# A change to a kernel

A Trainium2 kernel in raw Bass. Each change is traced through the code before it is run; then its result is given, and at the end why.

## The inputs

From the reference program:

~~~python
kernel_name = 'mk_adaln_ffn_d2_seqx_r4_a8d78d'
~~~

The reference program's inputs, by name, type and shape:

~~~text
x: float32 [8, 512, 256]
itok_B_0_3: int32 [8]
itok_B_0_8: int32 [8]
L0_cond_lora_A: float32 [4, 16, 256]
L0_cond_lora_B: float32 [4, 256, 16]
L0_cond_lang_embed: float32 [4, 256]
L0_ffn_clip_x: float32 [1]
L0_ffn_clip_down: float32 [1]
L0_ffn_w_gate: float32 [704, 256]
L0_ffn_w_up: float32 [704, 256]
L0_ffn_w_down: float32 [256, 704]
L1_cond_W1: float32 [10, 256, 64]
L1_cond_b1: float32 [10, 64]
L1_cond_W2: float32 [10, 64, 256]
L1_cond_b2: float32 [10, 256]
L1_cond_gamma: float32 [10, 256]
L1_cond_beta: float32 [10, 256]
L1_ffn_Wr: float32 [256, 9]
L1_ffn_Wg: float32 [9, 256, 704]
L1_ffn_Wu: float32 [9, 256, 704]
L1_ffn_Wd: float32 [9, 704, 256]
~~~

## The kernel

This version passes the check below. Parts that the changes do not touch are left out, as marked.

~~~python
from contextlib import ExitStack
import concourse.bass as bass
from concourse import mybir
P = 128
T = 4096
H = 256
I = 704
NB = 8
E = 9
REG = T + P
TILES = T * 2 // P + E - 1
DUMMY = E * REG
ROWS = DUMMY + P
PAY = 260
EC = E + 1
EW = 4 * I + 6 * H
MAGIC = 12582912.0
ALU = mybir.AluOpType
ACT = mybir.ActivationFunctionType
F32 = mybir.dt.float32
BF16 = mybir.dt.bfloat16
I32 = mybir.dt.int32
F16 = mybir.dt.float16
AX = mybir.AxisListType.X
AXY = mybir.AxisListType.XY
RMAX = bass.bass_isa.ReduceOp.max
CW = [P] * 5 + [I - 5 * P]
PW = [2 * I, 2 * I, 6 * H]
EXPO = 0x7F800000
SLOT = 6 * H
SOLO = 5
AHEAD = 6
def build_program(nc, xT, id0, id1, loraA, loraB, emb, clips, wg, wu, wd, W1, b1, W2, b2, gam, bet,
                  LT, Wr, Wg, Wu, Wd, out):
    ctx = ExitStack()
    with ctx:
        Xs = nc.dram_tensor("rows", (ROWS, PAY), F32, kind="Internal").ap()
        big = ctx.enter_context(nc.sbuf_tensor("big", [P, E * EW], F32))
        small = ctx.enter_context(nc.sbuf_tensor("small", [P, 14000], F32))
        ps = ctx.enter_context(nc.psum_tensor("ps", [P, 8, 512], F32))
# ... lines 41 to 43 left out
        def carve(base, at, shape, dt=F32):
            n = 1
            for s in shape:
                n *= s
            words = n if dt not in (BF16, F16) else (n + 1) // 2
            v = base[:, at[0]:at[0] + words]
            at[0] += words
            if dt != F32:
                v = v.bitcast(dt)
            if dt in (BF16, F16):
                v = v[:, 0:n]
            if len(shape) == 2:
                v = v.rearrange("p (a b) -> p a b", a=shape[0])
            if len(shape) == 3:
                v = v.rearrange("p (a b c) -> p a b c", a=shape[0], b=shape[1])
            return v
        a = [0]
        ident = carve(small, a, [P])
        onesf = carve(small, a, [P])
        identb = carve(small, a, [P], BF16)
        tri = carve(small, a, [P], BF16)
        onesb = carve(small, a, [P], BF16)
        D4 = carve(small, a, [4, E])
        RB = carve(small, a, [E])
# ... lines 68 to 87 left out
        SD = carve(small, a, [2])
        wd_at = a[0]
        wdT = carve(small, a, [6, H], BF16)
        WrS = carve(small, a, [2, E])
        padT = carve(small, a, [PAY])
# ... lines 93 to 102 left out
        spread = carve(small, a, [P])
        identh = carve(small, a, [P], F16)
        row5 = carve(small, a, [1])
        baseI = carve(small, a, [E], I32)
        common = a[0] = a[0] + -a[0] % 8
        a = [common]
        a[0] += 2048
        xin = carve(big, [3456], [NB, 2, 512])
        AT = carve(small, a, [NB, 32])
        BT = carve(big, [1400], [NB, H])
        embS = carve(small, a, [NB, 2])
        tT = carve(small, a, [2, 512])
        xq = carve(small, a, [2, 1024], BF16)
        wgT = carve(small, a, [2, 6 * P], BF16)
        wuT = carve(small, a, [2, 6 * P], BF16)
        sgb = carve(small, a, [4, 512])
        ub = carve(small, a, [2, 512])
        stages_end = a[0]
        assert a[0] <= 14000, a
        a = [common]
        W1S = carve(small, a, [3, P])
        b1S = carve(small, a, [3, 1])
        W2S = carve(small, a, [3, 2 * (P + EC)])
        gS = carve(small, a, [3, H])
        bS = carve(small, a, [3, H])
        a7 = [7 * EW]
        hq = carve(big, a7, [2, 6, 256], BF16)
        x1 = carve(big, a7, [3, 512])
        x1T = carve(big, a7, [2, 2, 256])
        assert a7[0] <= 8 * EW
        hT1 = carve(small, a, [2, 256])
        sqj = carve(small, a, [2, H], BF16)
        yl = carve(small, a, [2, 2, EC])
        ssq = carve(small, a, [2, 2])
        vpe = carve(small, a, [2, 2])
        rstd = carve(small, a, [2, 2])
        pay_at = a[0]
        pay = [carve(small, a, [4, PAY]) for _ in range(4)]
        Lg, Eq, L2, pos = [carve(small, a, [4, E]) for _ in range(4)]
        ohF = carve(small, a, [8 * E])
        df = carve(small, a, [4])
# ... lines 144 to 147 left out
        OH = carve(small, a, [2, 36], BF16)
# ... lines 149 to 152 left out
        TG = carve(small, a, [NB, P + 2 * EC])
# ... lines 154 to 161 left out
        GT, BW = [carve(big, al, [NB, 2, E]) for _ in range(2)]
# ... lines 163 to 165 left out
        GE = carve(small, a, [TILES, E])
        GA = carve(small, a, [TILES, E])
# ... lines 168 to 172 left out
        U = [carve(small, a, [TILES]) for _ in range(3)]
# ... lines 174 to 189 left out
        xse = [carve(big, eb, [PAY]) for _ in range(5)]
        xhe = [carve(big, eb, [2, H], F16) for _ in range(2)]
        xsTe = [carve(big, eb, [4, P], F16) for _ in range(2)]
        hide = [carve(big, eb, [I]) for _ in range(2)]
        hhe = [carve(big, eb, [2 * I], F16) for _ in range(3)]
        yw_e = [carve(big, eb, [H]) for _ in range(3)]
        wte = [carve(big, eb, [4]) for _ in range(9)]
        toke = [carve(big, eb, [1], I32) for _ in range(9)]
        hce = [carve(big, eb, [4]) for _ in range(4)]
        assert eb[0] <= 7 * EW + 1536
        def early(first, later):
            return lambda t: (first if t < SOLO else later)[t % len(later)]
        hB = bigf[:, 0:8 * 3072].rearrange("p (b c n) -> p b c n", b=8, c=6)
        cT = bigf[:, 8 * 3072:8 * 3072 + 8192].rearrange("p (b c) -> p b c", b=8)
        stage = bigf[:, 8 * EW:8 * EW + 4352]
        stg = stage[:, 0:1536].rearrange("p (c n) -> p c n", c=6)
        stu = stage[:, 1536:3072].rearrange("p (c n) -> p c n", c=6)
        std = bigf[:, 32768:32768 + 1408].rearrange("p (c n) -> p c n", c=2)
        qg = stage[:, 3072:3072 + 768].bitcast(BF16).rearrange("p (c n) -> p c n", c=6)
        qd = stage[:, 0:704].bitcast(BF16).rearrange("p (c n) -> p c n", c=2)
        names = ("const edge ids wg wu wr wd clip gb lt pad baseI par rgp xbp wt pt pc gu pd px hd ad rk htopp xp gate up dn "
                 "tT cT wev sig xm sil ub w2g hy hu x1 relu sq bsc ex w2s hsum hhi xhi sg ha hhi2 "
                 "wq mx rg sc cs xb xq prod prodp hmx dg one hq x1T yl vpe g rstd id aff lgt rt df oh place pos route "
                 "pm perm first tb rowI slotF offI turnI oneof U hsc hcp lo xlo xsT hid hsc2 hlo2 yw wc w "
                 "pad0 pad1 add0 add1 xk0 xk1 xst0 xst1 xst2 par0 par1 par2 hT0 hT1 hT2 xs0 xs1 xs2 xs3 xs4 "
                 "hl0 hl1 hl2 hl3").split()
        names += [f"in{b}" for b in range(NB)] + [f"hp{n}" for n in range(AHEAD)]
        names += [f"sc{b}{t}" for b in range(4) for t in range(4)]
        S = {n: ctx.enter_context(nc.semaphore("s_" + n)) for n in names}
        class Once:
            def __init__(self, e):
                self.e, self.seen, self.n = e, {}, {}
            def wait_ge(self, name, value):
                if value > self.seen.get(name, 0):
                    self.seen[name] = value
                    self.e.wait_ge(S[name], value)
            def up(self, name):
                self.n[name] = self.n.get(name, 0) + 1
                return self.n[name]
        POOL_NEG, POOL_PAD, POOL_ID, POOL_IDH, POOL_TG = 6, 17, 18, 19, 22
        WQ = (11, 22, 29)
        KX, KH = 5, 10
        RG_GT, RG_ALL = 4, 7
        XB_SPREAD, XB_WS, XB_UN = 3, 8, 11
        EARLY = 2
        def use(s, ring):
            return s // ring + 1
        def hq_after(s):
            return 2 * (s + 1) if s < EARLY else EARLY + s + 1
        def in_after(n):
            k, j = divmod(n, 3)
            if n < AHEAD:
                return f"hp{n}", (16, 16, 48)[j]
            return (f"hl{j}", (16, 16, 48)[j] * (k - 1)) if k < E - 1 else ("hl3", (16, 32, 80)[j])
        def sc_after(n):
            return 11 * (n // 3) + 4 * (n % 3) + 3
        def last_piece(t, j):
            return 3 * max(k for k in range(E) if -(-16 * k // 3) <= t) + j
        def prod_after(n):
            return ("prod" if n % 2 else "prodp"), n // 2 + 1
# ... lines 250 to 255 left out
        def pieces(t):
            return [n for n, at_ in begin.items() if at_ == t]
        def col(v, n):
            return v[:, n:n + 1]
        def slot_in(n):
            k, j = divmod(n, 3)
            o = 3 * EW + n * SLOT if n < AHEAD else 8 * EW + sum(PW[:j])
            return raw8[:, 0:PW[j]] if k == E - 1 else bigf[:, o:o + PW[j]]
        def halves_out(n):
            k, j = divmod(n, 3)
            w = PW[j] // 2
            o = k * EW + j * I
            hi, lo = bigf[:, o:o + w], bigf[:, o + EW // 2:o + EW // 2 + w]
            return hi.bitcast(F16), lo.bitcast(F16)
        def top(n):
            return ps[:, 7 if n < 3 else 5, 0:1]
        def factor(t, j):
            return U[j][:, t:t + 1] if t >= SOLO else col(wunx if j < 2 else wun, j)
        def channels(v):
            return v.rearrange("p (a n) -> p a n", a=2)[:, :, 0:P]
        def halves(v):
            return v.rearrange("p (a n) -> p a n", a=2)
        def psY(s, t):
            return ps[:, 2 + 2 * (s % 2) + t, :]
        def psC(s, t):
            return channels(psY(s, t)[:, 0:2 * (P + EC)])
        def hB_of(s):
            return hB[:, s // 2, :, 256 * (s % 2):256 * (s % 2) + 256]
        def gate_cols(k):
            return TG[:, :, 0:EC] if k else TG[:, :, EC + P:]
        def per_batch(v):
            return v.rearrange("p (b n) -> p b n", b=NB)
        def bc(v):
            return v.rearrange("p (t a) -> p t a", a=1).to_broadcast([P, 4, E])
        def bc9(v, inner):
            return v.rearrange("p (a n) -> p a n", a=1).to_broadcast([P, E, E]) if inner else v.rearrange(
                "p (n a) -> p n a", a=1).to_broadcast([P, E, E])
        psb = [ps[:, 6 + k, :].bitcast(BF16) for k in range(2)]
        psx = ps[:, 4, :].bitcast(F16)
        oh1, oh2 = [ohF[:, 36 * k:36 * k + 36].rearrange("p (t n) -> p t n", t=4) for k in range(2)]
# ... lines 296 to 304 left out
        ST = 16
# ... lines 306 to 308 left out
        def _(e):
            w = Once(e)
            def load_x(b):
                e.dma_start(xin[:, b], xT[:, :, 512 * b:512 * b + 512].rearrange("c p n -> p c n")).then_inc(S[f"in{b}"], 16)
            def load_lora(b):
                w.wait_ge("ids", 32)
                v = e.value_load(ids[0:1, b:b + 1], min_val=0, max_val=3)
                s = S[f"in{b}"]
                e.dma_start(AT[:, b:b + 1, :], loraA[bass.ds(v, 1)].rearrange("a p k -> p a k")).then_inc(s, 16)
                e.dma_start(BT[0:16, b:b + 1, :], loraB[bass.ds(v, 1)].rearrange("a r d -> r a d")).then_inc(s, 16)
                e.dma_start(embS[:, b:b + 1, :], emb[bass.ds(v, 1)].rearrange("a p k -> p a k")).then_inc(s, 16)
            def load_w(s, dst, src):
                e.dma_start(dst[:, 0:5, :], src[0:640].rearrange("(c p) h -> p c h", p=P)).then_inc(s, 16)
                e.dma_start(dst[0:64, 5, :], src[640:704]).then_inc(s, 16)
            def first_stage_done():
                w.wait_ge("pc", NB)
                w.wait_ge("tT", NB)
                w.wait_ge("cT", NB)
            def load_l1(b):
                if b < 3:
                    first_stage_done()
                w.wait_ge("aff", 2 * b - 4)
                v = e.value_load(ids[0:1, 8 + b:9 + b], min_val=0, max_val=9)
                r, s = b % 3, S[f"par{b % 3}"]
                e.dma_start(W1S[:, r:r + 1, :], W1[bass.ds(v, 1)].rearrange("a p k -> p a k")).then_inc(s, 16)
                e.dma_start(b1S[0:64, r:r + 1, :], b1[bass.ds(v, 1)].rearrange("a p k -> p a k")).then_inc(s, 16)
                e.dma_start(channels(W2S[0:64, r, :]), W2[bass.ds(v, 1)].rearrange("a p (c k) -> p (a c) k", c=2)).then_inc(s, 16)
                e.dma_start(channels(W2S[64:65, r, :]), b2[bass.ds(v, 1)].rearrange("a (c k) -> a c k", c=2)).then_inc(s, 16)
                e.dma_start(gS[:, r, :], gam[bass.ds(v, 1)].partition_broadcast(P)).then_inc(s, 16)
                e.dma_start(bS[:, r, :], bet[bass.ds(v, 1)].partition_broadcast(P)).then_inc(s, 16)
            def load_xk(s):
                if s < 2:
                    first_stage_done()
                w.wait_ge("x1T", s - 1)
                e.dma_start(xk[:, s % 2, :].rearrange("p (c n) -> p c n", c=2),
                            xT[:, :, 256 * s:256 * s + 256].rearrange("c p n -> p c n")).then_inc(S[f"xk{s % 2}"], 16)
            def store_x1(s):
                w.wait_ge("x1", s + 1)
                e.dma_start(out[256 * s:256 * s + 256, :].rearrange("(t p) n -> p t n", p=P),
                            x1[:, s % 3, :].rearrange("p (t n) -> p t n", t=2)).then_inc(S[f"xst{s % 3}"], 16)
            ranked = {}
            def wait_scattered(b):
                for t in range(4):
                    w.wait_ge(f"sc{b % 4}{t}", 32 * use(b, 4))
            def wait_rows():
                w.wait_ge("pad", 32)
                w.wait_ge("pad0", 80)
                w.wait_ge("pad1", 64)
                for b in range(last - 3, last + 1):
                    wait_scattered(b)
            def load_piece(n):
                k, j = divmod(n, 3)
                w.wait_ge("perm", 1)
                if n < AHEAD:
                    w.wait_ge("hq", hq_after(ST - 1))
                elif k < E - 1:
                    w.wait_ge("lo", n - 2 if n >= AHEAD + 3 else 0)
# ... lines 366 to 368 left out
                if k not in ranked:
                    ranked[k] = e.value_load(permI[0:1, k:k + 1], min_val=0, max_val=E - 1)
                x_, v, s = bass.ds(ranked[k], 1), slot_in(n), S[in_after(n)[0]]
                if j < 2:
                    e.dma_start(v, (Wg, Wu)[j][x_].rearrange("a p n -> p (a n)")).then_inc(s, 16)
# ... lines 374 to 378 left out
            def load_rows(t):
                if t < SOLO:
                    w.wait_ge("first", 1)
                    w.wait_ge("hq", hq_after(ST - 1))
                    w.wait_ge("pd", ST)
                    lb = 4 if t == 0 else 5
# ... lines 385 to 392 left out
                v = e.value_load(rowI[0:1, t:t + 1], min_val=0, max_val=DUMMY)
                e.dma_start(xs_(t), Xs[bass.ds(v, P), :]).then_inc(S[f"xs{t % 5}"], 16)
            def turn_hid(t):
                w.wait_ge("hhi2", t + 1)
                w.wait_ge("hlo2", t + 1)
                w.wait_ge("dn", t - 2)
                if t >= SOLO:
                    w.wait_ge("oneof", 1)
                e.dma_start_transpose(out=hTE_(t), in_=hh_(t)).then_inc(S[f"hT{t % 3}"], 16)
# ... lines 402 to 421 left out
            for r, v in enumerate((gam, bet)):
                e.dma_start(gb[0:80, r, :], v.rearrange("a (u n) -> (a u) n", n=32)).then_inc(S["gb"], 16)
            w.wait_ge("const", POOL_PAD)
            e.dma_start(out[T:T + P, :], padT[:, 0:H]).then_inc(S["pad"], 16)
            e.dma_start(Xs[DUMMY:DUMMY + P, :], padT).then_inc(S["pad"], 16)
# ... lines 427 to 447 left out
            for x in range(E):
                v = e.value_load(baseI[0:1, x:x + 1], min_val=0, max_val=DUMMY - P)
                e.dma_start(Xs[bass.ds(v, P), :], padT).then_inc(S[f"pad{x % 2}"], 16)
            for t in range(TILES + 3):
                for n in pieces(t - 3):
# ... lines 453 to 470 left out
            for s in range(ST - 3, ST):
                w.wait_ge(f"xst{s % 3}", 16 * use(s, 3))
            w.wait_ge("pad", 32)
            w.wait_ge("pad0", 80)
            w.wait_ge("pad1", 64)
        @block.tensor
        def _(e):
            w = Once(e)
            off = {}
            def project(b):
                w.wait_ge(f"in{b}", 64)
                w.wait_ge("tT", b - 1)
                e.matmul(ps[0:16, b % 2, :], AT[:, b, 0:16], xin[:, b, 0, :], start=True, stop=False)
                e.matmul(ps[0:16, b % 2, :], AT[:, b, 16:32], xin[:, b, 1, :], start=False, stop=True).then_inc(S["pt"], 1)
            def turn(j):
                w.wait_ge("wq", WQ[j])
                w.wait_ge("const", POOL_ID)
                w.wait_ge("wev", j)
                for k in range(2):
                    for c in range(6):
                        n = CW[c]
                        if j < 2:
                            o, i_, d = psb[k][:, P * c:P * c + n], qg[0:n, c, P * k:P * k + P], identb[0:n, 0:n]
                        else:
                            o, i_, d = psb[k][0:n, P * c:P * c + P], qd[:, k, P * c:P * c + n], identb
                        m = e.transpose(o, i_, d)
                m.then_inc(S["wt"], 1)
            def expand(b):
                w.wait_ge("tT", b + 1)
                w.wait_ge(f"in{b}", 64)
                w.wait_ge("cT", b - 1)
                for k in range(2):
                    m = e.matmul(ps[:, 2 + 2 * (b % 2) + k, :], BT[0:16, b, P * k:P * k + P], tT[0:16, b % 2, :], start=True, stop=True)
                m.then_inc(S["pc"], 1)
            def across(sc_value):
                w.wait_ge("sc", sc_value)
                w.wait_ge("const", POOL_PAD)
                w.wait_ge("wev", 3)
                e.matmul(ps[:, 7, 0:P], onesf, spread, start=True, stop=True).then_inc(S["par"], 1)
            def rank(b):
                oh = OH[:, b % 2, :]
                w.wait_ge("oh", b + 1)
                w.wait_ge("pos", b)
                w.wait_ge("xb", XB_UN)
                for t in range(5):
                    o = 9 * t if t < 4 else 64
                    for u in range(min(t + 1, 4)):
                        m = e.matmul(ps[:, 6, 128 + o:128 + o + 9], tri if u == t else onesb, oh[:, 9 * u:9 * u + 9],
                                     start=(u == 0), stop=(u == min(t, 3)))
                m.then_inc(S["rk"], 1)
            def logits_and_rows(s):
                b = s // 2
                w.wait_ge("x1T", s + 1)
                w.wait_ge("sq", s - 1)
                w.wait_ge("rg", RG_ALL)
                w.wait_ge("const", POOL_TG)
                w.wait_ge("xb", XB_UN)
                for t in range(2):
                    for k in range(2):
                        m = e.matmul(psY(s, t)[:, P * k:P * k + P + EC], x1T[:, s % 2, k, P * t:P * t + P],
                                     TG[:, b, 0:P + EC] if k else TG[:, b, EC:2 * EC + P],
                                     start=(k == 0), stop=True, skip_group_check=True)
                m.then_inc(S["px"], 1)
            def adapter_in(s):
                b = s // 2
                w.wait_ge("x1T", s + 1)
                w.wait_ge(f"par{b % 3}", 96 * use(b, 3))
                w.wait_ge("relu", s)
                for k in range(2):
                    m = e.matmul(ps[0:64, 7, 0:256], W1S[:, b % 3, 64 * k:64 * k + 64], x1T[:, s % 2, k, :], start=(k == 0), stop=(k == 1))
                m.then_inc(S["hd"], 1)
            def dense_down(s):
                w.wait_ge("sc", KH)
                w.wait_ge("sil", 6 * NB)
                w.wait_ge("hq", hq_after(s))
                w.wait_ge("x1T", s - 1)
                for k in range(2):
                    for c in range(6):
                        n = CW[c]
                        m = e.matmul(ps[:, s % 2, 256 * k:256 * k + 256], wdT[0:n, c, P * k:P * k + P], hq[0:n, s % 2, c, :],
                                     start=(c == 0), stop=(c == 5))
                m.then_inc(S["pd"], 1)
            def adapter_out(s):
                b = s // 2
                w.wait_ge("relu", s + 1)
                w.wait_ge("x1", s + 1)
                w.wait_ge("one", 1)
                w.wait_ge(f"par{b % 3}", 96 * use(b, 3))
                w.wait_ge("w2s", b + 1)
                for t in range(2):
                    m = e.matmul(psY(s, t)[:, 0:H + EC], hT1[0:65, s % 2, P * t:P * t + P], W2S[0:65, b % 3, 0:H + EC],
                                 start=False, stop=True, skip_group_check=True)
                m.then_inc(S["ad"], 1)
            def piece_top(n):
                w.wait_ge("hsum", 2 * n + 2)
                if n == 0:
                    w.wait_ge("relu", ST)
                else:
                    w.wait_ge("hsc", sc_after(n - 1))
                if n == 3:
                    w.wait_ge("sq", ST)
                e.matmul(top(n), onesb, col(wsb, n), start=True, stop=True).then_inc(S["htopp"], 1)
            def turn_rows(t):
                w.wait_ge("xlo", t + 1)
                w.wait_ge("xhi", t + 1)
                w.wait_ge("const", POOL_IDH)
                w.wait_ge("xsT", t)
                w.wait_ge("sq", ST)
                for k in range(4):
                    m = e.transpose(psx[:, P * k:P * k + P], xh_(t)[:, k // 2, P * (k % 2):P * (k % 2) + P], identh)
                m.then_inc(S["xp"], 1)
            def converted(t, j):
                w.wait_ge("hhi", last_piece(t, j) + 1)
                w.wait_ge("lo", last_piece(t, j) + 1)
            def proj(t, j):
# ... lines 586 to 590 left out
                if t == 0:
                    w.wait_ge("x1T", ST)
                    w.wait_ge("sq", ST - 1)
                    w.wait_ge("relu", ST)
                converted(t, j)
                o = off[t] if t >= SOLO else 0
                for h in range(2):
                    for n, (k, xp, wp) in enumerate([(k, *c) for k in range(2) for c in ((0, 0), (0, 1), (1, 0))]):
                        m = e.matmul(ps[:, 2 * j + h, 0:352], xsT_(t)[:, 2 * xp + k, :],
                                     bigh[:, bass.ds(o + wp * EW + (2 * j + k) * I + 352 * h, 352)], start=(n == 0), stop=(n == 5))
                m.then_inc(S[("gate", "up")[j]], 1)
            def down(t):
                w.wait_ge(f"hT{t % 3}", 16 * use(t, 3))
                w.wait_ge("yw", t)
                converted(t, 2)
                o = off[t] if t >= SOLO else 0
                terms = [(P, 5, 1, 5)] + [(P, *x) for c in range(5) for x in ((c, 0, c), (c, 1, c), (6 + c, 0, c))] + [(64, 5, 0, 5)]
                for n, (rows, hc_, wp, c) in enumerate(terms):
                    m = e.matmul(ps[:, 7, 0:H], hTE_(t)[0:rows, hc_, :], bigh[0:rows, bass.ds(o + wp * EW + 4 * I + H * c, H)],
                                 start=(n == 0), stop=(n == len(terms) - 1))
                m.then_inc(S["dn"], 1)
# ... lines 612 to 631 left out
            e.matmul(ps[:, 6, 256:336], onesf[0:80, :], spread[0:80, 0:80], start=True, stop=True).then_inc(S["xbp"], 1)
            w.wait_ge("edge", 2)
            w.wait_ge("rg", RG_ALL)
            w.wait_ge("xb", XB_UN)
# ... lines 636 to 686 left out
        def _(e):
            w = Once(e)
            def evac_t(b):
                w.wait_ge("pt", b + 1)
                w.wait_ge("pc", b - 1)
                e.activation(tT[0:16, b % 2, :], ps[0:16, b % 2, :], ACT.Copy).then_inc(S["tT"], 1)
            def evac_c(b):
                w.wait_ge("pc", b + 1)
                w.wait_ge(f"in{b}", 64)
                for k in range(2):
                    m = e.activation(cT[:, b, 512 * k:512 * k + 512], ps[:, 2 + 2 * (b % 2) + k, :], ACT.Identity, bias=embS[:, b, k:k + 1])
                m.then_inc(S["cT"], 1)
            def evac_w(j):
                w.wait_ge("wt", j + 1)
                for k in range(2):
                    if j < 2:
                        m = e.activation((wgT, wuT)[j][:, k, 0:I], psb[k][:, 0:I], ACT.Copy)
                    else:
                        e.activation(wdT[:, 0:5, P * k:P * k + P], psb[k][:, 0:640].rearrange("p (c n) -> p c n", c=5), ACT.Copy)
                        m = e.activation(wdT[0:64, 5, P * k:P * k + P], psb[k][0:64, 640:768], ACT.Copy)
                m.then_inc(S["wev"], 1)
            def quantise_x(b):
                w.wait_ge("sc", KX)
                w.wait_ge("cT", b + 1)
                e.activation(cT[:, b, :], cT[:, b, :], ACT.Copy, bias=MAGIC, scale=sc[:, 1:2]).then_inc(S["xm"], 1)
            def squares(s):
                r = s % 2
                w.wait_ge("g", s + 1)
                w.wait_ge("vpe", s - 1)
                w.wait_ge("sq", s)
                for t in range(2):
                    m = e.activation(halves(sqj[:, t, :]), psC(s, t), ACT.Square, bias=yl[:, r, t, E:EC], accum_out=ssq[:, r, t:t + 1])
                m.then_inc(S["sq"], 1)
            def shift_h(s):
                w.wait_ge("sc", KH)
                e.activation(hB_of(s), hB_of(s), ACT.Copy, bias=MAGIC, scale=sc[:, 3:4]).then_inc(S["hy"], 1)
            def floor_h(s):
                w.wait_ge("hy", s + 1)
                w.wait_ge("pd", s - 1)
                w.wait_ge("const", POOL_NEG)
                w.wait_ge("gu", 6 * NB)
                e.activation(hq[:, s % 2], hB_of(s), ACT.Relu, bias=negm).then_inc(S["hu"], 1)
            def evac_x1(s):
                o = 2 + 2 * (s % 2)
                w.wait_ge("px", s + 1)
                w.wait_ge(f"xst{s % 3}", 16 * (s // 3))
                e.activation(x1[:, s % 3, :].rearrange("p (t a n) -> p t a n", t=2, a=2),
                             ps[:, o:o + 2, 0:2 * (P + EC)].rearrange("p t (a n) -> p t a n", a=2)[:, :, :, 0:P], ACT.Copy).then_inc(S["x1"], 1)
            def relu(s):
                b = s // 2
                w.wait_ge("hd", s + 1)
                w.wait_ge(f"par{b % 3}", 96 * use(b, 3))
                w.wait_ge("ad", s - 1)
                e.activation(hT1[0:64, s % 2, :], ps[0:64, 7, 0:256], ACT.Relu, bias=b1S[0:64, b % 3, :]).then_inc(S["relu"], 1)
            def adapter_gate(b):
                w.wait_ge(f"par{b % 3}", 96 * use(b, 3))
                w.wait_ge("w2g", 1)
                w.wait_ge("ad", 2 * b - 4)
                e.activation(W2S[0:65, b % 3, P:P + EC], W2G[0:65, EC * b:EC * b + EC], ACT.Copy).then_inc(S["w2s"], 1)
            def scale_beta(b):
                w.wait_ge(f"par{b % 3}", 96 * use(b, 3))
                w.wait_ge("xb", XB_UN)
                e.activation(bS[:, b % 3, :], bS[:, b % 3, :], ACT.Copy, scale=xsc[:, 3:4]).then_inc(S["bsc"], 1)
            def second_weight(b):
                w.wait_ge("df", b + 1)
                w.wait_ge("route", b)
                e.activation(exd, df, ACT.Exp, scale=xsc[:, 4:5]).then_inc(S["ex"], 1)
            def piece_sum(n):
                w.wait_ge(*in_after(n))
                if n == 0:
                    w.wait_ge("hq", hq_after(ST - 1))
                if n >= 9:
                    w.wait_ge("lo", AHEAD)
                e.activation(halves_out(n)[0], slot_in(n), ACT.Square, accum_out=col(wsum, n)).then_inc(S["hsum"], 1)
                w.wait_ge("hsum", 2 * n + 1)
                e.activation(col(wsb, n), col(wsum, n), ACT.Copy).then_inc(S["hsum"], 1)
            def piece_hi(n):
                w.wait_ge("hsc", sc_after(n))
                e.activation(halves_out(n)[0], slot_in(n), ACT.Copy, scale=col(wsc, n)).then_inc(S["hhi"], 1)
            def x_hi(t):
                w.wait_ge(f"xs{t % 5}", 16 * use(t, 5))
                w.wait_ge("xp", t - 1)
                e.activation(xh_(t)[:, 0, :], xs_(t)[:, 0:H], ACT.Copy).then_inc(S["xhi"], 1)
            def silu(t):
                w.wait_ge("gate", t + 1)
                if t >= SOLO:
                    w.wait_ge("U", last_piece(t, 0) + 1)
                else:
                    w.wait_ge("hsc", sc_after(0) + 1)
                w.wait_ge("hlo2", t - 1)
                e.activation(hid_(t).rearrange("p (a n) -> p a n", a=2), ps[:, 0:2, 0:352], ACT.Silu, scale=factor(t, 0)).then_inc(S["sg"], 1)
            def h_bound(t):
                w.wait_ge("hid", t + 1)
                w.wait_ge(f"hT{t % 3}", 16 * (t // 3))
                w.wait_ge("w", t - 3)
                e.activation(hh_(t)[:, 0:I], hid_(t), ACT.Abs, accum_out=hc_of(t)[:, 0:1]).then_inc(S["ha"], 1)
            def h_hi(t):
                w.wait_ge("hsc2", 3 * t + 3)
                e.activation(hh_(t)[:, 0:I], hid_(t), ACT.Copy, scale=hc_of(t)[:, 2:3]).then_inc(S["hhi2"], 1)
# ... lines 786 to 798 left out
            e.activation(sig, cl, ACT.Sigmoid).then_inc(S["sig"], 1)
            w.wait_ge("const", POOL_PAD)
            e.activation(first_silu[:, 0:1], pcol, ACT.Silu)
            quantise_x(0)
# ... lines 803 to 859 left out
        def _(e):
            w = Once(e)
            placed = {}
            def quantise_w(j):
                st, sem, n, qb = ((stg, "wg", 6, qg), (stu, "wu", 6, qg), (std, "wd", 2, qd))[j]
                w.wait_ge(sem, 16 if j == 2 else 32)
                w.wait_ge("edge", 4)
                e.tensor_reduce(swg[:, j, 0:n], st, AX, ALU.max, apply_absolute_value=True).then_inc(S["wq"], 1)
                w.wait_ge("wq", w.up("wq"))
                e.tensor_scalar(swg[:, j, 0:n], swg[:, j, 0:n], 1.0 / 127.0, None, ALU.mult).then_inc(S["wq"], 1)
                w.wait_ge("wq", w.up("wq"))
                e.reciprocal(rwg[:, j, 0:n], swg[:, j, 0:n]).then_inc(S["wq"], 1)
                w.wait_ge("wq", w.up("wq"))
                for c in range(n):
                    e.tensor_scalar(st[:, c, :], st[:, c, :], rwg[:, j, c:c + 1], MAGIC, ALU.mult, ALU.add).then_inc(S["wq"], 1)
                    m = w.up("wq")
                w.wait_ge("wq", m)
                e.tensor_scalar(st, st, MAGIC + 127.0, MAGIC - 128.0, ALU.min, ALU.max).then_inc(S["wq"], 1)
                w.wait_ge("wq", w.up("wq"))
                w.wait_ge("wt", j)
                e.tensor_scalar(qb, st, MAGIC, None, ALU.subtract).then_inc(S["wq"], 1)
                assert w.up("wq") == WQ[j]
            def largest_c(b):
                w.wait_ge("cT", b + 1)
                e.tensor_reduce(mx[:, b:b + 1], cT[:, b, :], AX, ALU.max, apply_absolute_value=True).then_inc(S["mx"], 1)
            def scale(at_, parts, n):
                e.tensor_reduce(sc[:, at_:at_ + 1], parts, AX, ALU.max).then_inc(S["sc"], 1)
                w.wait_ge("sc", w.up("sc"))
                w.wait_ge("const", POOL_ID)
                e.tensor_scalar(spread, ident, sc[:, at_:at_ + 1], None, ALU.mult).then_inc(S["sc"], 1)
                w.up("sc")
# ... lines 891 to 898 left out
            def clip_x(b):
                w.wait_ge("xm", b + 1)
                w.wait_ge("gu", 6 * (b - 1))
                e.tensor_scalar(xq[:, b % 2, :], cT[:, b, :], MAGIC + 127.0, MAGIC, ALU.min, ALU.subtract).then_inc(S["xq"], 1)
                w.wait_ge("xq", 2 * b + 1)
                e.tensor_scalar(xq[:, b % 2, :], xq[:, b % 2, :], -128.0, None, ALU.max).then_inc(S["xq"], 1)
            def top_of_pair(p):
                w.wait_ge(*prod_after(2 * p))
                w.wait_ge(*prod_after(2 * p + 1))
                e.tensor_reduce(hmx[:, p:p + 1], hB[:, p // 3, 2 * (p % 3):2 * (p % 3) + 2], AXY, ALU.max,
                                apply_absolute_value=True).then_inc(S["hmx"], 1)
            def residual(s):
                w.wait_ge("pd", s + 1)
                w.wait_ge("dg", 1)
                w.wait_ge(f"xk{s % 2}", 16 * use(s, 2))
                w.wait_ge("hd", s - 1)
                for k in range(2):
                    m = e.scalar_tensor_tensor(x1T[:, s % 2, k, :], ps[:, s % 2, 256 * k:256 * k + 256], SD[:, k:k + 1],
                                               xk[:, s % 2, 256 * k:256 * k + 256], ALU.mult, ALU.add)
                m.then_inc(S["x1T"], 1)
            def clip_h(s):
                if s < EARLY:
                    w.wait_ge("hy", s + 1)
                    w.wait_ge("gu", 6 * NB)
                    e.tensor_scalar(hq[:, s % 2], hB_of(s), MAGIC + 127.0, MAGIC, ALU.min, ALU.subtract).then_inc(S["hq"], 1)
                    w.wait_ge("hq", 2 * s + 1)
                    e.tensor_scalar(hq[:, s % 2], hq[:, s % 2], -128.0, None, ALU.max).then_inc(S["hq"], 1)
                else:
                    w.wait_ge("hu", s - EARLY + 1)
                    e.tensor_scalar(hq[:, s % 2], hq[:, s % 2], 255.0, -128.0, ALU.min, ALU.add).then_inc(S["hq"], 1)
            def variance(s):
                r = s % 2
                w.wait_ge("sq", s + 1)
                w.wait_ge("xb", XB_UN)
                w.wait_ge("rstd", s - 1)
                e.tensor_scalar(vpe[:, r, :], ssq[:, r, :], eps2[:, 0:1], eps2[:, 1:2], ALU.mult, ALU.add).then_inc(S["vpe"], 1)
            def positions(b):
                w.wait_ge("rk", b + 1)
                w.wait_ge("const", POOL_PAD)
                w.wait_ge("route", b)
                e.tensor_tensor(pos, ps[:, 6, 128:164].rearrange("p (t n) -> p t n", t=4),
                                base.rearrange("p (a n) -> p a n", a=1).to_broadcast([P, 4, E]), ALU.add).then_inc(S["place"], 1)
                w.wait_ge("place", b + 1)
                e.tensor_tensor(base, ps[:, 6, 192:201], base, ALU.add).then_inc(S["pos"], 1)
# ... lines 943 to 957 left out
            def logits(s):
                b, r = s // 2, s % 2
                w.wait_ge("rstd", s + 1)
                w.wait_ge("xb", XB_WS)
                if b:
                    w.wait_ge("rt", placed["L2"])
                for t in range(2):
                    m = e.scalar_tensor_tensor(Lg[:, 2 * r + t, :], yl[:, r, t, 0:E], rstd[:, r, t:t + 1], bWr[:, E * b:E * b + E], ALU.mult, ALU.add)
                m.then_inc(S["lgt"], 1)
            def affine(s):
                b, r = s // 2, s % 2
                pv = pay[b % 4][:, 2 * r:2 * r + 2, :]
                w.wait_ge("rstd", s + 1)
                w.wait_ge("g", s + 1)
                w.wait_ge("bsc", b + 1)
                for t in range(2):
                    m = e.scalar_tensor_tensor(pv[:, t, 0:H], pv[:, t, 0:H], rstd[:, r, t:t + 1], bS[:, b % 3, :], ALU.mult, ALU.add)
                m.then_inc(S["aff"], 1)
# ... lines 976 to 1044 left out
            def first_tiles():
                e.tensor_scalar(row5, perm[:, 0:1], float(REG), None, ALU.mult).then_inc(S["pm"], 1)
                w.wait_ge("pm", w.up("pm"))
                e.tensor_scalar(rowF[:, 0:SOLO], io72[:, 0:SOLO], 128.0, row5, ALU.mult, ALU.add).then_inc(S["pm"], 1)
                w.wait_ge("pm", w.up("pm"))
                e.tensor_copy(rowI[:, 0:SOLO], rowF[:, 0:SOLO])
                e.tensor_scalar(slotF[:, 0:SOLO], rowF[:, 0:SOLO], pcol, None, ALU.add).then_inc(S["first"], 1)
            def piece_scale(n):
                un = col(wun, n)
                w.wait_ge("htopp", n + 1)
                e.tensor_scalar(un.bitcast(I32), top(n).bitcast(I32), 1, EXPO, ALU.logical_shift_right, ALU.bitwise_and).then_inc(S["hsc"], 1)
                w.wait_ge("hsc", w.up("hsc"))
                e.tensor_scalar(un, un, 2.0 ** -113, 2.0 ** 49, ALU.max, ALU.mult).then_inc(S["hsc"], 1)
                w.wait_ge("hsc", w.up("hsc"))
                e.reciprocal(col(wsc, n), un).then_inc(S["hsc"], 1)
                assert w.up("hsc") == sc_after(n)
                if n % 3 < 2:
                    e.tensor_scalar(col(wunx, n), un, xsc[:, 4:5], None, ALU.mult).then_inc(S["hsc"], 1)
                    w.up("hsc")
            def piece_lo(n, part):
                pw = PW[n % 3]
                hi, lo = halves_out(n)
                a_, b_ = pw * part[0] // 2, pw * (part[-1] + 1) // 2
                w.wait_ge("hhi", n + 1)
                m = e.scalar_tensor_tensor(lo[:, a_:b_], slot_in(n)[:, a_:b_], col(wsc, n), hi[:, a_:b_], ALU.mult, ALU.subtract)
                if part[-1] == 1 and n % 3 == 2:
                    m.then_inc(S["hcp"], 1)
                    w.wait_ge("hcp", w.up("hcp"))
                    e.tensor_copy(lo[64:128, 5 * H:6 * H], hi[64:128, 5 * H:6 * H]).then_inc(S["lo"], 1)
                elif part[-1] == 1:
                    m.then_inc(S["lo"], 1)
            def unscale(n):
                k, j = divmod(n, 3)
                src = col(wun if j == 2 else wunx, n)
                t0 = -(-16 * k // 3)
                w.wait_ge("hsc", sc_after(n) + (j < 2))
                w.wait_ge("U", n - 2)
                w.wait_ge("oneof", 1)
                e.scalar_tensor_tensor(U[j][:, t0:TILES], one_of[:, t0:TILES, k], src, U[j][:, t0:TILES], ALU.mult, ALU.add).then_inc(S["U"], 1)
# ... lines 1084 to 1136 left out
            def table_scales():
                e.tensor_scalar(one_of[:, :, 0:1], GE[:, :, 0:1], -1.0, 1.0, ALU.mult, ALU.add)
                e.tensor_tensor(one_of[:, :, 1:E - 1], GE[:, :, 0:E - 2], GE[:, :, 1:E - 1], ALU.subtract)
                e.tensor_copy(one_of[:, :, E - 1], GE[:, :, E - 2])
                e.memset(small[:, u_at:u_at + 3 * TILES], 0.0).then_inc(S["oneof"], 1)
                for n in range(3):
                    unscale(n)
            def x_lo(t):
                w.wait_ge("xhi", t + 1)
                w.wait_ge("xp", t - 1)
                e.tensor_tensor(xh_(t)[:, 1, :], xs_(t)[:, 0:H], xh_(t)[:, 0, :], ALU.subtract).then_inc(S["xlo"], 1)
            def evac_rows(t):
                w.wait_ge("xp", t + 1)
                w.wait_ge("up", t - 1)
                e.tensor_copy(xsT_(t), psx[:, 0:4 * P].rearrange("p (k n) -> p k n", k=4)).then_inc(S["xsT"], 1)
            def unscaled(t, j):
                if t >= SOLO:
                    w.wait_ge("U", last_piece(t, j) + 1)
                else:
                    w.wait_ge("hsc", sc_after(j) + (j < 2))
            def times(t):
                v = hid_(t).rearrange("p (a n) -> p a n", a=2)
                w.wait_ge("sg", t + 1)
                w.wait_ge("up", t + 1)
                unscaled(t, 1)
                e.scalar_tensor_tensor(v, ps[:, 2:4, 0:352], factor(t, 1), v, ALU.mult, ALU.mult).then_inc(S["hid"], 1)
            def h_scale(t):
                c = hc_of(t)
                w.wait_ge("ha", t + 1)
                w.wait_ge("w", t - 3)
                e.tensor_scalar(c[:, 1:2].bitcast(I32), c[:, 0:1].bitcast(I32), EXPO, None, ALU.bitwise_and).then_inc(S["hsc2"], 1)
                w.wait_ge("hsc2", 3 * t + 1)
                e.tensor_scalar(c[:, 1:2], c[:, 1:2], 2.0 ** -100, 2.0 ** -14, ALU.max, ALU.mult).then_inc(S["hsc2"], 1)
                w.wait_ge("hsc2", 3 * t + 2)
                e.reciprocal(c[:, 2:3], c[:, 1:2]).then_inc(S["hsc2"], 1)
            def h_lo(t):
                w.wait_ge("hhi2", t + 1)
                w.wait_ge(f"hT{t % 3}", 16 * (t // 3))
                for o, a_, b_ in ((I, 5 * P, I), (6 * P, 0, 5 * P)):
                    m = e.scalar_tensor_tensor(hh_(t)[:, o:o + b_ - a_], hid_(t)[:, a_:b_], hc_of(t)[:, 2:3], hh_(t)[:, a_:b_], ALU.mult, ALU.subtract)
                m.then_inc(S["hlo2"], 1)
            def finish(t):
                w.wait_ge("w", t + 1)
                w.wait_ge("dn", t + 1)
                if t >= 3:
                    w.wait_ge(f"add{(t - 3) % 2}", 16 * use(t - 3, 2))
                unscaled(t, 2)
                e.tensor_scalar(yw_(t), ps[:, 7, 0:H], wt_(t)[:, 3:4], factor(t, 2), ALU.mult, ALU.mult).then_inc(S["yw"], 1)
            for z in (wgT, wuT):
                e.memset(z[:, :, I:6 * P], 0.0).then_inc(S["edge"], 1)
            e.memset(stg[64:128, 5, :], 1.0).then_inc(S["edge"], 1)
            e.memset(stu[64:128, 5, :], 1.0).then_inc(S["edge"], 1)
            quantise_w(0)
            quantise_w(1)
            largest_c(0)
            for i in range(2, NB + 1):
                if i == 4:
                    quantise_w(2)
                largest_c(i - 1)
            w.wait_ge("wr", 16)
            w.wait_ge("lt", 128)
            for k in range(2):
                wr_ = WrS[:, k:k + 1, :].to_broadcast([P, NB, E])
                for to, at_ in ((GT, 130), (BW, 132)):
                    e.tensor_tensor(to[:, :, k, :], wr_, LTs[:, :, at_ + k:at_ + k + 1].to_broadcast([P, NB, E]), ALU.mult).then_inc(S["rg"], 1)
            w.wait_ge("mx", NB)
            scale(0, mx, 0)
            w.wait_ge("sc", KX)
            for j in range(2):
                e.tensor_scalar(cs[:, j, :], swg[:, j, :], sc[:, 0:1], None, ALU.mult).then_inc(S["cs"], 1)
            w.wait_ge("rgp", 1)
            e.tensor_copy(bWr, ps[:, 5, 0:NB * E]).then_inc(S["rg"], 1)
            w.wait_ge("const", POOL_TG)
            for k in range(2):
                e.scalar_tensor_tensor(gate_cols(k)[:, :, 0:E], per_batch(ps[:, 6, 0:NB * E]), -1.0 / H, GT[:, :, k, :], ALU.mult, ALU.add).then_inc(S["rg"], 1)
# ... lines 1212 to 1328 left out
        def _(e):
            w = Once(e)
            loose = dict(channel_multiplier=0, allow_small_or_imprecise_dtypes=True)
            def products(n):
                b, c = divmod(n, 6)
                w.wait_ge("ub", n // 2 + 1)
                w.wait_ge("sil", n + 1)
                e.tensor_tensor(hB[:, b, c, :], ub[:, (n // 2) % 2, :], sgb[:, n % 4, :], ALU.mult).then_inc(S["prodp"], 1)
            def power(s):
                r = s % 2
                w.wait_ge("vpe", s + 1)
                w.wait_ge("aff", s - 1)
                w.wait_ge("lgt", s - 1)
                e.tensor_tensor(rstd[:, r, :], vpe[:, r, :], mhalf, ALU.pow).then_inc(S["rstd"], 1)
            def tokens(s):
                b, r = s // 2, s % 2
                w.wait_ge("sc", KH)
                w.wait_ge("gu", 6 * NB)
                w.wait_ge("sil", 6 * NB)
                for t in range(4):
                    w.wait_ge(f"sc{b % 4}{t}", 32 * (b // 4))
                e.iota(pay[b % 4][:, 2 * r:2 * r + 2, 259:260].bitcast(I32), [[P, 2], [0, 1]], base=256 * s, channel_multiplier=1).then_inc(S["id"], 1)
            def scatter(b, half):
                w.wait_ge("route", b + 1)
                w.wait_ge("aff", 2 * b + half + 1)
                w.wait_ge("id", 2 * b + half + 1)
                for t in range(2 * half, 2 * half + 2):
                    for k in range(2):
                        e.indirect_dma_start(out=Xs[:, :], out_offset=bass.IndirectOffsetOnAxis(ap=posI[b % 4][:, k, t:t + 1], axis=0),
                                             in_=pay[b % 4][:, t, :], in_offset=None).then_inc(S[f"sc{b % 4}{t}"], 16)
            def side(t):
                x_, w_ = xs_(t), wt_(t)
                w.wait_ge(f"xs{t % 5}", 16 * use(t, 5))
                if t >= 9:
                    w.wait_ge(f"add{(t - 9) % 2}", 16 * use(t - 9, 2))
                e.tensor_copy(tok_(t), x_[:, 259:260].bitcast(I32)).then_inc(S["wc"], 1)
                w.wait_ge("yw", t - 8)
                w.wait_ge("first" if t < SOLO else "slotF", 1)
                e.tensor_scalar(w_[:, 0:1], x_[:, 258:259], slotF[:, t:t + 1], 1.0, ALU.is_equal, ALU.subtract).then_inc(S["wc"], 1)
                w.wait_ge("wc", 4 * t + 2)
                e.tensor_scalar(w_[:, 1:2], w_[:, 0:1], x_[:, 257:258], None, ALU.mult).then_inc(S["wc"], 1)
                e.tensor_scalar(w_[:, 2:3], w_[:, 0:1], 1.0, x_[:, 256:257], ALU.add, ALU.mult).then_inc(S["wc"], 1)
            def weigh(t):
                w_ = wt_(t)
                w.wait_ge("wc", 4 * t + 4)
                w.wait_ge("hsc2", 3 * t + 3)
                e.tensor_scalar(w_[:, 3:4], w_[:, 2:3], w_[:, 1:2], hc_of(t)[:, 1:2], ALU.subtract, ALU.mult).then_inc(S["w"], 1)
            def add_rows(t):
# ... lines 1377 to 1389 left out
                elif t >= 2:
                    w.wait_ge(f"add{t % 2}", 16 * use(t - 2, 2))
                e.indirect_dma_start(out=out[:, :], out_offset=bass.IndirectOffsetOnAxis(ap=tok_(t), axis=0),
                                     in_=yw_(t), in_offset=None, compute_op=ALU.add).then_inc(S[f"add{t % 2}"], 16)
            e.memset(ident, 0.0).then_inc(S["const"], 1)
# ... lines 1395 to 1399 left out
            e.memset(padT, 0.0).then_inc(S["const"], 1)
            w.wait_ge("const", 7)
            e.affine_select(out=ident, in_=ident, compare_op=ALU.not_equal, fill=1.0, base=0, pattern=[[-1, P]],
                            channel_multiplier=1).then_inc(S["const"], 1)
            e.affine_select(out=tri, in_=tri, compare_op=ALU.is_ge, fill=1.0, base=0, pattern=[[-1, P]],
                            channel_multiplier=1).then_inc(S["const"], 1)
            e.iota(D4, [[0, 4], [-1, E]], base=E, **loose).then_inc(S["const"], 1)
            e.iota(RB, [[REG, E]], base=0, **loose).then_inc(S["const"], 1)
            e.iota(base, [[REG, E]], base=0, **loose).then_inc(S["const"], 1)
            e.iota(io9, [[1, E]], base=0, **loose).then_inc(S["const"], 1)
            e.memset(perm[:, E:E + 1], float(E)).then_inc(S["const"], 1)
            e.iota(io72, [[1, TILES]], base=0, **loose).then_inc(S["const"], 1)
            e.iota(pcol, [[0, 1]], base=0, channel_multiplier=1, allow_small_or_imprecise_dtypes=True).then_inc(S["const"], 1)
            e.iota(padT[:, 259:260].bitcast(I32), [[0, 1]], base=T, channel_multiplier=1).then_inc(S["const"], 1)
            w.wait_ge("const", POOL_PAD)
            e.tensor_copy(identb, ident).then_inc(S["const"], 1)
            e.tensor_copy(identh, ident).then_inc(S["const"], 1)
            e.tensor_copy(TG[:, :, EC:EC + P], ident.rearrange("p (a n) -> p a n", a=1).to_broadcast([P, NB, P])).then_inc(S["const"], 1)
            e.memset(TG[:, :, E:EC], -1.0 / H).then_inc(S["const"], 1)
            e.memset(TG[:, :, EC + P + E:], -1.0 / H).then_inc(S["const"], 1)
            w.wait_ge("ids", 32)
            w.wait_ge("wq", WQ[2])
            for b in range(NB):
                v = e.value_load(ids[0:1, 8 + b:9 + b], min_val=0, max_val=9)
                e.dma_start(LTs[:, b:b + 1, :], LT[bass.ds(v, 1)].rearrange("a p k -> p a k")).then_inc(S["lt"], 16)
            for n in range(0, 6 * NB, 2):
                products(n)
            for i in range(3, 18):
                if i >= 4:
                    power(i - 4)
                b, half = divmod(i - 7, 2)
                if i >= 7:
                    scatter(b, half)
                tokens(i - 3)
            power(ST - 2)
            scatter(5, 1)
            tokens(ST - 1)
            power(ST - 1)
            scatter(6, 0)
            scatter(6, 1)
            scatter(last, 0)
# ... lines 1441 to 1449 left out
def kernel(x, itok_B_0_3, itok_B_0_8, L0_cond_lora_A, L0_cond_lora_B, L0_cond_lang_embed, L0_ffn_clip_x,
# ... lines 1451 to 1456 left out
    def split(a, k):
        a = np.asarray(a)
        lead, n = a.shape[:-2], a.shape[-1]
        a = a.reshape(*lead, k, 128, n)
        return np.ascontiguousarray(np.swapaxes(a, -3, -2)).reshape(*lead, 128, k * n)
# ... lines 1462 to 1465 left out
    ins = {
# ... lines 1467 to 1477 left out
        "wd": np.asarray(L0_ffn_w_down),
        "W1": split(L1_cond_W1, 2),
        "b1": np.asarray(L1_cond_b1).reshape(10, 64, 1),
        "W2": np.asarray(L1_cond_W2),
# ... lines 1482 to 1491 left out
    for name, a in ins.items():
        a = np.ascontiguousarray(a)
        arrays["in_" + name] = a
        aps[name] = nc.dram_tensor("in_" + name, a.shape, mb.dt.from_np(a.dtype), kind="ExternalInput").ap()
    out = nc.dram_tensor("out_0", (4096 + 128, 256), mb.dt.float32, kind="ExternalOutput").ap()
# ... lines 1497 to 1501 left out
~~~

## The check

Each version is built for the chip and then run in the instruction-level simulator with its race detector on. The run must end, and the outputs must be finite and agree with the reference within bounds. A version can fail by a data race, a semaphore race, a deadlock, NaN or inf, wrong values, a read of memory that it has not written, or a refusal by the build. The simulator fills memory that was never written with NaN and refuses most reads of bytes that still belong to an earlier tile.

## Change 1, to the kernel above

~~~diff
--- before.py
+++ after.py
@@ -120,7 +120,7 @@
         stages_end = a[0]
         assert a[0] <= 14000, a
         a = [common]
-        W1S = carve(small, a, [3, P])
+        W1S = carve(small, a, [3, P + 64])
         b1S = carve(small, a, [3, 1])
         W2S = carve(small, a, [3, 2 * (P + EC)])
         gS = carve(small, a, [3, H])
@@ -207,6 +207,7 @@
         std = bigf[:, 32768:32768 + 1408].rearrange("p (c n) -> p c n", c=2)
         qg = stage[:, 3072:3072 + 768].bitcast(BF16).rearrange("p (c n) -> p c n", c=6)
         qd = stage[:, 0:704].bitcast(BF16).rearrange("p (c n) -> p c n", c=2)
+        stage_bf = stage[:, 0:768].bitcast(BF16)
         names = ("const edge ids wg wu wr wd clip gb lt pad baseI par rgp xbp wt pt pc gu pd px hd ad rk htopp xp gate up dn "
                  "tT cT wev sig xm sil ub w2g hy hu x1 relu sq bsc ex w2s hsum hhi xhi sg ha hhi2 "
                  "wq mx rg sc cs xb xq prod prodp hmx dg one hq x1T yl vpe g rstd id aff lgt rt df oh place pos route "
@@ -330,7 +331,7 @@
                 w.wait_ge("aff", 2 * b - 4)
                 v = e.value_load(ids[0:1, 8 + b:9 + b], min_val=0, max_val=9)
                 r, s = b % 3, S[f"par{b % 3}"]
-                e.dma_start(W1S[:, r:r + 1, :], W1[bass.ds(v, 1)].rearrange("a p k -> p a k")).then_inc(s, 16)
+                e.dma_start(W1S[:, r:r + 1, 0:P], W1[bass.ds(v, 1)].rearrange("a p k -> p a k")).then_inc(s, 16)
                 e.dma_start(b1S[0:64, r:r + 1, :], b1[bass.ds(v, 1)].rearrange("a p k -> p a k")).then_inc(s, 16)
                 e.dma_start(channels(W2S[0:64, r, :]), W2[bass.ds(v, 1)].rearrange("a p (c k) -> p (a c) k", c=2)).then_inc(s, 16)
                 e.dma_start(channels(W2S[64:65, r, :]), b2[bass.ds(v, 1)].rearrange("a (c k) -> a c k", c=2)).then_inc(s, 16)
@@ -488,12 +489,8 @@
                 w.wait_ge("wev", j)
                 for k in range(2):
                     for c in range(6):
-                        n = CW[c]
-                        if j < 2:
-                            o, i_, d = psb[k][:, P * c:P * c + n], qg[0:n, c, P * k:P * k + P], identb[0:n, 0:n]
-                        else:
-                            o, i_, d = psb[k][0:n, P * c:P * c + P], qd[:, k, P * c:P * c + n], identb
-                        m = e.transpose(o, i_, d)
+                        i_ = qg[:, c, P * k:P * k + P] if j < 2 else stage_bf[:, I * k + P * c:I * k + P * c + P]
+                        m = e.transpose(psb[k][:, P * c:P * c + P], i_, identb)
                 m.then_inc(S["wt"], 1)
             def expand(b):
                 w.wait_ge("tT", b + 1)
@@ -537,17 +534,17 @@
                 w.wait_ge(f"par{b % 3}", 96 * use(b, 3))
                 w.wait_ge("relu", s)
                 for k in range(2):
-                    m = e.matmul(ps[0:64, 7, 0:256], W1S[:, b % 3, 64 * k:64 * k + 64], x1T[:, s % 2, k, :], start=(k == 0), stop=(k == 1))
+                    m = e.matmul(ps[:, 7, 0:256], W1S[:, b % 3, 64 * k:64 * k + P], x1T[:, s % 2, k, :], start=(k == 0), stop=(k == 1))
                 m.then_inc(S["hd"], 1)
             def dense_down(s):
                 w.wait_ge("sc", KH)
                 w.wait_ge("sil", 6 * NB)
                 w.wait_ge("hq", hq_after(s))
                 w.wait_ge("x1T", s - 1)
+                w.wait_ge("edge", 6)
                 for k in range(2):
                     for c in range(6):
-                        n = CW[c]
-                        m = e.matmul(ps[:, s % 2, 256 * k:256 * k + 256], wdT[0:n, c, P * k:P * k + P], hq[0:n, s % 2, c, :],
+                        m = e.matmul(ps[:, s % 2, 256 * k:256 * k + 256], wdT[:, c, P * k:P * k + P], hq[:, s % 2, c, :],
                                      start=(c == 0), stop=(c == 5))
                 m.then_inc(S["pd"], 1)
             def adapter_out(s):
@@ -1186,6 +1183,8 @@
                 e.memset(z[:, :, I:6 * P], 0.0).then_inc(S["edge"], 1)
             e.memset(stg[64:128, 5, :], 1.0).then_inc(S["edge"], 1)
             e.memset(stu[64:128, 5, :], 1.0).then_inc(S["edge"], 1)
+            e.memset(W1S[:, :, P:], 0.0).then_inc(S["edge"], 1)
+            e.memset(wdT[64:P, 5, :], 0.0).then_inc(S["edge"], 1)
             quantise_w(0)
             quantise_w(1)
             largest_c(0)
~~~

### Trace

1. The hunks in order.
- `W1S` grows from `[3, P]` to `[3, P + 64]`, 384 to 576 words, so the printed carves after it in that chain, up to `OH`, move up 192 words.
- `stage_bf` is a new bf16 view of stage words 0 to 767, 1536 elements.
- The W1 load writes only `W1S[:, r:r + 1, 0:P]`.
- `turn` transposes full 128 by 128 blocks into banks 6 and 7. For `j == 2` it reads `stage_bf`.
- `adapter_in` takes 128 weight columns and writes all partitions of bank 7, columns 0:256.
- `dense_down` waits `edge` 6 and contracts all 128 rows in chunk 5.
- Two memsets on the vector queue each increment `edge`.

2. Do the shifted carves meet first-stage buffers? Relative to `common`, the first-stage chain skips 2048 words, then AT ends at 2304, embS 2320, tT 3344, xq 4368, wgT 5136, wuT 5904, sgb 7952, ub 8976. The second chain now runs W1S to 576, b1S 579, W2S 1407, gS 2175, bS 2943, hT1 3455, sqj 3711, yl through rstd 3763, pay 7923, Lg through pos 8067, ohF 8139, df 8143. The DMAs of `load_l1` for b = 0, 1, 2 write up to 2943. They touch AT, embS and part of tT, whose last uses are covered by `first_stage_done`, which waits `pc`, `tT` and `cT` at NB. They stay below xq at 3344.

3. hT1 formerly ended at 3263 and now reaches 3455, inside xq. `relu(s)` writes it after `hd`, which follows `x1T`, which follows `pd`. `dense_down` waits `sc` KH and `sil` 6 * NB. These writes come after the gate/up work. The constant row announced by `one` is written on an unprinted line; its place cannot be checked, and no fault is assigned to it. Lg now enters ub, but `logits` waits `rstd`, behind the same chain. `tokens` itself waits `gu` and `sil` at 6 * NB.

4. Does TG, which Pool fills early, move onto a first-stage buffer? Its carve follows unprinted lines 149 to 152. The chain printed up to the earlier gap, at line 144, ends at 8143, still 833 words below `stages_end`. Whether the carve is lifted to `stages_end` is not shown, so nothing is charged. The final size of `small` cannot be formed either; the growth of `W1S` is 768 bytes inside an already fixed tensor.

5. Are the padded W1 columns valid? The memset writes columns 128:192 of all three slots, words 128 to 191, 320 to 383 and 512 to 575, inside the skipped 2048 words. The DMA writes 0:128 of each slot, so the bytes are disjoint. For k = 0 the matmul reads 0:128; for k = 1 it reads 64:192. Output partitions 0:64 receive the original two products. Partitions 64:128 receive finite values that `relu` ignores through `ps[0:64, 7, 0:256]`. Bank 7 was already guarded for the lower half: the next `adapter_in` waits `relu` s. The earlier `across` result is consumed before `x1T` can advance.

6. Is `edge` 6 reachable and unambiguous? The loop over wgT and wuT gives 2, stg and stu give 4, and the added pair gives 6, all issued on VectorE before `quantise_w(0)`. That function needs 4. PE passes `dense_down(0)` with the sixth increment before the first `adapter_in`, whose x1T depends on `pd`. The new memsets are therefore ordered before both reads.

7. Is chunk 5 of the dense contraction zero below row 64? `wdT[64:P, 5, :]` is zeroed, and `evac_w(2)` writes only `wdT[0:64, 5, ...]` there. hq rows come from hB chunk 5. The wgT and wuT tails from I to 6P are zeroed. Those rows quantise to zero, so finite zero times zero is added.

8. For j = 0 and 1, rows 64:128 of qg chunk 5 come from the stage memset to 1.0, quantised by `tensor_scalar(qb, st, ...)` over all partitions. The transposed block ends at bf16 column 768 of a 1024-column bank. The evacuation reads only 0:I. These blocks are written and finite.

9. Which bytes does j = 2 read? `qd` occupies 1408 bf16 elements, words 0 to 703. With k = 0, c = 0 the slice is 0:128. A middle case, k = 1, c = 2, is 960:1088. With k = 0, c = 5 it is 640:768, whose last 64 elements are the start of k = 1, finite. With k = 1, c = 5 it is 1344:1472. Elements 1408:1472 lie past `qd`, in words 704 to 735. They are inside `stage_bf`, so this is in bounds.

10. What do words 704 to 735 hold? They are stg chunk 2, columns 192:224. `quantise_w(0)` left `st` there after `e.tensor_scalar(st, st, MAGIC + 127.0, MAGIC - 128.0, ALU.min, ALU.max)`: fp32 values MAGIC + q. The final subtract writes to qg, not back to st. `quantise_w(2)` overwrites only std and words 0 to 703. The bytes are written and ordered by `WQ[2]` = 29, so neither an unwritten read nor a race follows.

11. What are those words as bf16? MAGIC is 0x4B400000. For q = 5 the halves are 0x4B40 and 0x0005, finite. For q = -1 the word is 0x4B3FFFFF, and the low half 0xFFFF is a bf16 NaN. Each q from -127 to -1 gives a low half 0xFF81 to 0xFFFF, all NaN. Signed weights over 128 partitions and 32 columns make such words practically certain.

12. Does the NaN travel? The transpose is `in.T @ identity`, so each input column governs one output partition. Elements 1408:1472 land in partitions 64:128 of bank 7, bf16 columns 640:768. Valid partitions 0:64 stay clean. `evac_w(2)` reads `psb[k][0:64, 640:768]`, so the NaN partitions are not copied to wdT. In fp32 terms they are columns 320:384 of bank 7; the printed bank-7 reads stay within 0:256. The final output is not visibly contaminated, but a PE instruction consumes and emits NaN on the way.

13. The remaining changes close. The ranked suspicion is the last wd transpose: NaN on every schedule at `turn(2)`, k = 1, c = 5. Whether the simulator objects to NaN in rows nobody evacuates is the open point; the Trainium skill does not say. The forecast is a non-finite value caught on the way, with a considerable chance that it stays harmless and the numbers agree.

Verdict before the run: it produces NaN or inf (chance of passing: 42 in 100).

### Result

The version passed the check. It also gave the right result on a Trainium2 chip.

## Why change 1 passed

A near version failed with a data race:

~~~text
RaceCondition: Serialization hazard (Pool instruction with Q7 core 4 writing SBUF partitions 64-79 then Pool instruction with Q7 core 0 writing SBUF partitions 64-79): the earlier instruction is Pool instruction #28 and engine Pool is only synchronized with Pool instructions through #22 when the current instruction issues; two Q7 cores both reading, or both writing, the same 16 SBUF partitions at the same time can corrupt data and hang the Pool engine (seen on trn2 hardware). Make the Pool engine wait for the earlier instruction's completion before it issues the current one.
Earlier instruction:
[cut]
~~~

From that version to this one:

~~~diff
--- before.py
+++ after.py
@@ -228,5 +228,5 @@
                 self.n[name] = self.n.get(name, 0) + 1
                 return self.n[name]
-        POOL_NEG, POOL_PAD, POOL_ID, POOL_IDH, POOL_TG, POOL_ZERO = 6, 17, 18, 19, 22, 24
+        POOL_NEG, POOL_PAD, POOL_ID, POOL_IDH, POOL_TG = 6, 17, 18, 19, 22
         WQ = (11, 22, 29)
         KX, KH = 5, 10
@@ -542,5 +542,5 @@
                 w.wait_ge("hq", hq_after(s))
                 w.wait_ge("x1T", s - 1)
-                w.wait_ge("const", POOL_ZERO)
+                w.wait_ge("edge", 6)
                 for k in range(2):
                     for c in range(6):
@@ -1184,4 +1184,6 @@
             e.memset(stg[64:128, 5, :], 1.0).then_inc(S["edge"], 1)
             e.memset(stu[64:128, 5, :], 1.0).then_inc(S["edge"], 1)
+            e.memset(W1S[:, :, P:], 0.0).then_inc(S["edge"], 1)
+            e.memset(wdT[64:P, 5, :], 0.0).then_inc(S["edge"], 1)
             quantise_w(0)
             quantise_w(1)
@@ -1415,6 +1417,4 @@
             e.memset(TG[:, :, E:EC], -1.0 / H).then_inc(S["const"], 1)
             e.memset(TG[:, :, EC + P + E:], -1.0 / H).then_inc(S["const"], 1)
-            e.memset(W1S[:, :, P:], 0.0).then_inc(S["const"], 1)
-            e.memset(wdT[64:P, 5, :], 0.0).then_inc(S["const"], 1)
             w.wait_ge("ids", 32)
             w.wait_ge("wq", WQ[2])
~~~

The easiest place to break is the two zero fills. `wdT[64:P, 5, :]` starts at partition 64, while `W1S[:, :, P:]` covers all partitions.

In the near version both memsets ran on Pool with no wait between them. A Pool operand starting at 64 puts core 0 on partitions 64-79; one starting at 0 puts core 4 there. The message names exactly that overlap, with Pool synchronized only through #22. The last Pool wait before the fills is for `POOL_PAD`, so #22 is the `padT` iota; the W1S memset is the sixth Pool instruction after it, which is #28. The current one is the wdT memset, the one printed Pool write that starts at 64. The rule is the message's; the Trainium skill's GPSIMD page agrees that consecutive Pool instructions do not hold the cores together.

Here both fills are VectorE memsets, where no Q7 cores take part. They raise `edge` to 5 and 6, and `w.wait_ge("edge", 6)` in `dense_down` holds PE until both are complete. `adapter_in` follows through `pd` and `x1T`.

The other risk, bf16 halves of stale fp32 words in `stage_bf`, ends in partitions 64:128 of the last block. `evac_w` reads `psb[k][0:64, 640:768]`, so nothing printed consumes them, and the outputs stay finite and right.

The trace in hindsight. Step 13 went wrong. It ranked "NaN on every schedule" as the fault, although step 12 had already followed those values to PSUM rows that `psb[k][0:64, 640:768]` never reads. It called the simulator's response to NaN in unread PSUM an open point, yet forecast a failure from it without support. By `out = in.T @ identity`, each input column reaches only its own output partition, so even a multiply by zeros could not spread it to rows 0:64. Step 12 also says that the printed bank 7 reads stay within 0:256, which is false: for the last wd block `evac_w` itself reads fp32 columns 0:320 on all partitions and 320:384 on partitions 0:64. The NaN lies in 320:384 on partitions 64:128, which no printed read takes after `turn(2)`, so its conclusion stands.

Step 11's bit arithmetic holds, but whether such words were present in the data is not run; the pass does not say.

Step 6 rightly closed `edge` at 6, yet no step asked why these fills sit on VectorE, nor compared their start partitions, 0 and 64, which would conflict on Pool. The layout sums of step 2 recount correctly, and the passing version shows no second fault.

To carry over. When a transpose is widened into padding, follow the padding to the partitions that the evacuation reads before calling a stale value a failure. If zero fills are issued on Pool, compare the start partitions of consecutive ones and look for a wait between them.
